# A change to a kernel

A Trainium2 kernel in Tile for eight cores. Each change is traced through the code before it is run; then its result is given, and at the end why.

## The inputs

From the reference program:

~~~python
kernel_name = 'mk_seq_preln_d1_jaxref_r4_102af7'
~~~

The reference program's inputs, by name, type and shape, before any split over the cores:

~~~text
L0_attn_x: bfloat16 [8, 512, 256]
L0_attn_qkv_w: bfloat16 [768, 256]
L0_attn_out_w: bfloat16 [256, 256]
L0_ffn_w1_w: bfloat16 [1024, 256]
L0_ffn_w1_s: bfloat16 [1024]
L0_ffn_w2_w: bfloat16 [1024, 256]
L0_ffn_w2_s: bfloat16 [1024]
L0_ffn_h1_w: bfloat16 [1024, 1024]
L0_ffn_h1_s: bfloat16 [1024]
L0_ffn_h2_w: bfloat16 [1024, 1024]
L0_ffn_h2_s: bfloat16 [1024]
L0_ffn_w3_w: bfloat16 [256, 1024]
L0_ffn_w3_s: bfloat16 [256]
~~~

## The kernel

This version passes the check below. Lines that stand in the diff are not repeated here, as marked.

~~~python
import numpy as np
import concourse.bass as bass
import concourse.tile as tile
# ... lines 4 to 9 stand in the diff
def input_shard_spec():
    return {
        "L0_attn_x": (ALL, None, None),
        "L0_ffn_w1_w": (ALL, None),
        "L0_ffn_w1_s": (ALL,),
        "L0_ffn_w2_w": (ALL, None),
        "L0_ffn_w2_s": (ALL,),
        "L0_ffn_h1_w": (ALL, None),
        "L0_ffn_h1_s": (ALL,),
        "L0_ffn_h2_w": (ALL, None),
        "L0_ffn_h2_s": (ALL,),
        "L0_ffn_w3_w": (None, ALL),
    }
def _constants():
    import ml_dtypes
    ident = np.eye(128, dtype=np.float32)
    perm = np.zeros((128, 256), np.float32)
    for h in range(8):
        for d in range(16):
            perm[16 * h + d, 32 * h + d] = 1.0
        for i in range(8):
            perm[16 * h + 2 * i + 1, 32 * h + 16 + 2 * i] = -1.0
            perm[16 * h + 2 * i, 32 * h + 16 + 2 * i + 1] = 1.0
    p = np.arange(128)
    jm = ((p[:, None] // 32 == p[None, :] // 32) & (p[:, None] % 16 == p[None, :] % 16)).astype(np.float32)
    diag = (p[:, None] <= p[None, :]).astype(np.float32)
    prev = (p[:, None] >= p[None, :]).astype(np.float32)
    prev0 = np.maximum(prev, (p[:, None] < 4).astype(np.float32))
    inv = (1.0 / np.float32(10000.0) ** (np.arange(0, 16, 2, dtype=np.float32) / np.float32(16))).astype(np.float32)
    ang = (np.arange(512, dtype=np.float32)[None, :] * inv[p % 8][:, None]).astype(np.float32)
    trig = np.where((p % 32 < 16)[:, None], np.cos(ang), np.sin(ang)).astype(np.float32)
    t, h = np.arange(4), np.arange(16)
    km = (4 * t[None, :, None] + p[:, None, None] // 32 == h[None, None, :]).astype(np.float32)
    km = np.repeat(km[..., None], 4, 3).reshape(128, 256)
# ... lines 44 to 50 stand in the diff
    out = outs[0]
    x = ins["L0_attn_x"]
    c1, c2 = _constants()
    c1_d = nc.inline_tensor(c1, name="const_first")
    c2_d = nc.inline_tensor(c2, name="const_second")
    groups = [list(range(8))]
    from contextlib import ExitStack
    with ExitStack() as es:
        sb = es.enter_context(tc.sbuf_pool(name="sb", bufs=1))
        wk = es.enter_context(tc.sbuf_pool(name="wk", bufs=2))
        pS = es.enter_context(tc.psum_pool(name="pS", bufs=2))
        pO = es.enter_context(tc.psum_pool(name="pO", bufs=2))
        pG = es.enter_context(tc.psum_pool(name="pG", bufs=2))
        def big(name):
            return pS.tile([128, 2, 512], F32, name=name, tag="s")
        def one(name, shape=(128, 512), dt=F32):
            return pG.tile(list(shape), dt, name=name, tag="g")
        def acc(name, shape=(128, 512), dt=F32):
            return pO.tile(list(shape), dt, name=name, tag="o")
# ... lines 70 to 141 stand in the diff
        hA = sb.tile([128, 8, 512], BF, name="hA")
        hB = sb.tile([128, 8, 512], BF, name="hB")
        hC = sb.tile([128, 8, 512], BF, name="hC")
        ob = sb.tile([128, 4, 256], BF, name="ob")
        send1 = sb.tile([128, 4, 128], BF, name="send1")
        send2 = sb.tile([128, 8, 128], BF, name="send2")
        send3 = sb.tile([128, 10, 128], BF, name="send3")
# ... lines 149 to 236 stand in the diff
            nc.tensor.matmul(ps[:], lhsT=sel, rhs=v1[:, 0, :, :].rearrange("p h d -> p (h d)"), start=True, stop=True)
            nc.vector.tensor_tensor(out=vg[:], in0=ps[:], in1=vmask, op=ALU.mult)
        def globals_p():
            ps = one("pg", (64, 256))
# ... lines 241 to 321 stand in the diff
                ps = big("ph")
                for j in range(2):
                    for kt in range(8):
                        nc.tensor.matmul(ps[:, j, 0:n], lhsT=ev[:, 2 * mp + j, kt, :], rhs=src[:, kt, tok], start=kt == 0, stop=kt == 7)
                nc.scalar.activation(out=dst[:, 2 * mp : 2 * mp + 2, tok], in_=ps[:, :, 0:n], func=ACT.Gelu)
        def last(hf):
            for t in (2 * hf, 2 * hf + 1):
                ps = one("pl", (128, 256))
                for kt in range(8):
# ... lines 331 to 353 stand in the diff
        layer(every3, hB, hC, slice(256, 512))
        last(1)
        allo = sb.tile([128, 8, 1024], BF, name="allo")
        with tc.collective(replica_groups=groups, shared_outs=[allo[:]], sems=1) as cc:
            inc = cc.remote_dma_broadcast_einops(allo[:], ob[:].rearrange("p a b -> p (a b)"), remote_sem=cc.sems[0], repeat="R p f -> S p R f")
            cc.wait_inc(cc.sems[0], inc, acquire=[allo[:]])
        for r in range(8):
            eng = nc.sync if r % 2 else nc.scalar
            eng.dma_start(out=out[r].rearrange("(t p) e -> p t e", p=128), in_=allo[:, r, :].rearrange("p (t e) -> p t e", t=4))
~~~

## The check

Each version is built for the chip and then run in the instruction-level simulator with its race detector on. The run must end, and the outputs must be finite and agree with the reference within bounds. A version can fail by a data race, a semaphore race, a deadlock, NaN or inf, wrong values, a read of memory that it has not written, or a refusal by the build. The simulator fills memory that was never written with NaN and refuses most reads of bytes that still belong to an earlier tile. Tile gives a tile its slot at its first write; tiles of one tag take their slots in the order in which the code first writes them, while other ready work may be reordered; a deadlock over slots is found when the kernel is built.

## Change 1, to the kernel above

~~~diff
--- before.py
+++ after.py
@@ -4,6 +4,8 @@
 from concourse import mybir
 BF = mybir.dt.bfloat16
 F32 = mybir.dt.float32
+I32 = mybir.dt.int32
+E = mybir.EngineType
 ACT = mybir.ActivationFunctionType
 ALU = mybir.AluOpType
 ALL = ("core_a", "core_b", "hbm")
@@ -44,7 +46,8 @@
     vm = np.repeat((p[:, None] // 4 == h[None, :]).astype(np.float32)[..., None], 17, 2).reshape(128, 272)
     sel = (p[:, None] == (np.arange(64) % 4)[None, :]).astype(np.float32)
     first = np.concatenate([ident, perm * 0.25, perm], 1)
-    second = np.concatenate([trig, jm, diag, prev0, diag, prev, diag, prev, diag, km, vm, sel], 1)
+    ones = np.ones((128, 128), np.float32)
+    second = np.concatenate([trig, jm, diag, prev0, diag, prev, diag, prev, diag, km, vm, sel, ones], 1)
     return first.astype(ml_dtypes.bfloat16), second.astype(ml_dtypes.bfloat16)
 def kernel(tc, ins, outs):
     nc = tc.nc
@@ -70,72 +73,59 @@
         k1 = sb.tile([128, 640], BF, name="k1")
         xt = sb.tile([128, 4, 256], BF, name="xt")
         wq = sb.tile([128, 6, 256], BF, name="wq")
-        k2 = sb.tile([128, c2.shape[1]], BF, name="k2")
+        k2 = sb.tile([128, 640], BF, name="k2")
+        k3 = sb.tile([128, c2.shape[1] - 640], BF, name="k3")
         w12 = sb.tile([128, 2, 256], BF, name="w12")
         h1n = sb.tile([128, 1024], BF, name="h1n")
         h2n = sb.tile([128, 1024], BF, name="h2n")
         w3n = sb.tile([128, 2, 128], BF, name="w3n")
-        scl = sb.tile([128, 6], BF, name="scl")
+        scl = sb.tile([128, 4], BF, name="scl")
+        scl3 = sb.tile([128, 2], BF, name="scl3")
         wo = sb.tile([128, 2, 256], BF, name="wo")
         xr = x[0].rearrange("(t p) e -> p t e", p=128)
         wqr = ins["L0_attn_qkv_w"].rearrange("(t p) e -> p t e", p=128)
         nc.sync.dma_start(out=xt[:, 0:2, :], in_=xr[:, 0:2, :])
         nc.scalar.dma_start(out=k1[:], in_=c1_d[:, :])
         nc.sync.dma_start(out=wq[:, 0:4, :], in_=wqr[:, 0:4, :])
-        nc.scalar.dma_start(out=k2[:, 0:640], in_=c2_d[:, 0:640])
+        nc.scalar.dma_start(out=k2[:], in_=c2_d[:, 0:640])
         nc.sync.dma_start(out=xt[:, 2:4, :], in_=xr[:, 2:4, :])
         nc.sync.dma_start(out=wq[:, 4:6, :], in_=wqr[:, 4:6, :])
+        for i, n in enumerate(["w1_s", "w2_s", "h1_s", "h2_s"]):
+            nc.gpsimd.dma_start(out=scl[:, i : i + 1], in_=ins["L0_ffn_" + n].rearrange("(p o) -> p o", o=1))
+        nc.sync.dma_start(out=k3[:], in_=c2_d[:, 640:])
         nc.sync.dma_start(out=w12[:, 0, :], in_=ins["L0_ffn_w1_w"][:, :])
         nc.sync.dma_start(out=w12[:, 1, :], in_=ins["L0_ffn_w2_w"][:, :])
-        nc.gpsimd.dma_start(out=h1n[:], in_=ins["L0_ffn_h1_w"][:, :])
-        for i, n in enumerate(["w1_s", "w2_s", "h1_s", "h2_s"]):
-            nc.gpsimd.dma_start(out=scl[:, i : i + 1], in_=ins["L0_ffn_" + n].rearrange("(p o) -> p o", o=1))
-        nc.sync.dma_start(out=k2[:, 640:], in_=c2_d[:, 640:])
+        nc.sync.dma_start(out=h1n[:], in_=ins["L0_ffn_h1_w"][:, :])
         nc.sync.dma_start(out=h2n[:], in_=ins["L0_ffn_h2_w"][:, :])
         nc.sync.dma_start(out=w3n[:], in_=ins["L0_ffn_w3_w"].rearrange("(t p) e -> p t e", p=128))
-        nc.sync.dma_start(out=scl[:, 4:6], in_=ins["L0_ffn_w3_s"].rearrange("(t p) -> p t", p=128))
+        nc.sync.dma_start(out=scl3[:], in_=ins["L0_ffn_w3_s"].rearrange("(t p) -> p t", p=128))
         nc.sync.dma_start(out=wo[:], in_=ins["L0_attn_out_w"].rearrange("(t p) e -> p t e", p=128))
         ident = k1[:, 0:128]
         perms = [k1[:, 128:384], k1[:, 384:640]]
         trig = k2[:, 0:512]
         jm = k2[:, 512:640]
-        maskA = k2[:, 640 : 640 + 384]
-        maskB = k2[:, 1024:1536]
-        kmask = k2[:, 1536:1792].rearrange("p (t h g) -> p t h g", t=4, h=16)
-        vmask = k2[0:64, 1792:2064]
-        sel = k2[:, 2064:2128]
+        maskA = k3[:, 0:384]
+        maskB = k3[:, 384:896]
+        kmask = k3[:, 896:1152].rearrange("p (t h g) -> p t h g", t=4, h=16)
+        vmask = k3[0:64, 1152:1424]
+        sel = k3[:, 1424:1488]
+        ones = k3[:, 1488:1616]
         halfc = sb.tile([128, 4], F32, name="halfc")
         nc.gpsimd.memset(halfc[:], -0.5)
-        def layernorm(src, dst, n):
-            st = wk.tile([128, n, 6], F32, name="st")
-            mv = wk.tile([128, n, 2], F32, name="mv")
-            rs = wk.tile([128, n], F32, name="rs")
-            for i in range(n):
-                nc.vector.bn_stats(out=st[:, i, :], in_=src(i))
-                nc.vector.bn_aggr(out=mv[:, i, :], in_=st[:, i, :])
-            nc.vector.tensor_scalar(out=rs[:], in0=mv[:, :, 1], scalar1=1e-5, scalar2=None, op0=ALU.add)
-            nc.gpsimd.tensor_tensor(out=rs[:], in0=rs[:], in1=halfc[:, 0:n], op=ALU.pow)
-            for i in range(n):
-                nc.vector.tensor_scalar(
-                    out=dst(i), in0=src(i), scalar1=mv[:, i, 0:1], scalar2=rs[:, i : i + 1],
-                    op0=ALU.subtract, op1=ALU.mult,
-                )
-        def transposes(ps, blocks):
-            for i, b in enumerate(blocks):
-                nc.tensor.transpose(ps[:, i, :], b, ident)
         wqT = sb.tile([128, 2, 2, 512], BF, name="wqT")
         wvT = sb.tile([128, 2, 256], BF, name="wvT")
         woT = sb.tile([128, 2, 256], BF, name="woT")
         xn = sb.tile([128, 4, 256], BF, name="xn")
-        xnT = sb.tile([128, 2, 512], BF, name="xnT")
+        xnT = [sb.tile([128, 2, 256], BF, name=f"xnT{i}") for i in range(2)]
         qT = sb.tile([128, 4, 512], BF, name="qT")
         kR = sb.tile([128, 4, 512], BF, name="kR")
         kT = sb.tile([128, 4, 512], BF, name="kT")
         v1 = sb.tile([128, 4, 16, 17], BF, name="v1")
-        nc.gpsimd.memset(v1[:, :, :, 16:17], 1.0)
         kg = sb.tile([128, 4, 16, 4], BF, name="kg")
         vg = sb.tile([64, 272], BF, name="vg")
         pgs = sb.tile([64, 256], BF, name="pgs")
+        on = sb.tile([128, 4, 256], BF, name="on")
+        rc = sb.tile([128, 4, 16], F32, name="rc")
         x2 = sb.tile([128, 4, 256], F32, name="x2")
         xn2 = sb.tile([128, 4, 256], BF, name="xn2")
         xn2T = sb.tile([128, 2, 512], BF, name="xn2T")
@@ -149,88 +139,122 @@
         every1 = sb.tile([128, 8, 4, 128], BF, name="every1")
         every2 = sb.tile([128, 8, 8, 128], BF, name="every2")
         every3 = sb.tile([128, 8, 10, 128], BF, name="every3")
-        sclf = sb.tile([128, 6], F32, name="sclf")
-        def attn_weights():
-            for qk in range(2):
-                ps = big("pw")
-                for kt in range(2):
-                    for fb in range(2):
-                        nc.tensor.matmul(
-                            ps[:, kt, fb * 256 : fb * 256 + 256], lhsT=wq[:, 2 * qk + fb, kt * 128 : kt * 128 + 128],
-                            rhs=perms[qk], start=True, stop=True,
-                        )
-                for kt in range(2):
-                    if qk == 0:
-                        nc.scalar.copy(out=wqT[:, qk, kt, :], in_=ps[:, kt, :])
-                    else:
-                        nc.vector.tensor_copy(out=wqT[:, qk, kt, :], in_=ps[:, kt, :])
+        sclf = sb.tile([128, 4], F32, name="sclf")
+        sclf3 = sb.tile([128, 2], F32, name="sclf3")
+        def stats(src, n, tag):
+            st = wk.tile([128, n, 6], F32, name="st", tag="st" + tag)
+            mv = wk.tile([128, n, 2], F32, name="mv", tag="mv" + tag)
+            rs = wk.tile([128, n], F32, name="rs", tag="rs" + tag)
+            for i in range(n):
+                nc.vector.bn_stats(out=st[:, i, :], in_=src(i))
+            for i in range(n):
+                nc.vector.bn_aggr(out=mv[:, i, :], in_=st[:, i, :])
+            nc.vector.tensor_scalar(out=rs[:], in0=mv[:, :, 1], scalar1=1e-5, scalar2=None, op0=ALU.add)
+            nc.gpsimd.tensor_tensor(out=rs[:], in0=rs[:], in1=halfc[:, 0:n], op=ALU.pow)
+            return mv, rs
+        def normalize(src, dst, mv, rs, n):
+            for i in range(n):
+                nc.vector.tensor_scalar(
+                    out=dst(i), in0=src(i), scalar1=mv[:, i, 0:1], scalar2=rs[:, i : i + 1],
+                    op0=ALU.subtract, op1=ALU.mult,
+                )
+        def transposes(ps, blocks):
+            for i, b in enumerate(blocks):
+                nc.tensor.transpose(ps[:, i, :], b, ident)
+        def qk_weights(qk):
+            ps = big("pw")
+            for kt in range(2):
+                for fb in range(2):
+                    nc.tensor.matmul(
+                        ps[:, kt, fb * 256 : fb * 256 + 256], lhsT=wq[:, 2 * qk + fb, kt * 128 : kt * 128 + 128],
+                        rhs=perms[qk], start=True, stop=True,
+                    )
+            return ps
+        def v_weights():
             ps = one("pwv", (128, 4, 128), BF)
             transposes(ps, [wq[:, 4 + fb, kt * 128 : kt * 128 + 128] for kt in range(2) for fb in range(2)])
             nc.scalar.copy(out=wvT[:].rearrange("p k (f c) -> p (k f) c", c=128), in_=ps[:])
-        def qkv_in(hf):
+        def x_transpose(hf):
             t0 = 2 * hf
-            tok = slice(256 * hf, 256 * hf + 256)
-            layernorm(lambda i: xt[:, t0 + i, :], lambda i: xn[:, t0 + i, :], 2)
             ps = one("pxT", (128, 4, 128), BF)
             transposes(ps, [xn[:, t0 + t, k * 128 : k * 128 + 128] for k in range(2) for t in range(2)])
-            nc.vector.tensor_copy(out=xnT[:, :, tok], in_=ps[:].rearrange("p (k t) c -> p k (t c)", k=2))
-        def qkv(hf):
+            nc.vector.tensor_copy(out=xnT[hf][:], in_=ps[:].rearrange("p (k t) c -> p k (t c)", k=2))
+        def rope(hf, qk, tp, ps):
+            tok = slice(256 * hf, 256 * hf + 256)
+            dst = kR if qk else qT
+            for j in range(2):
+                for kt in range(2):
+                    c = (2 * tp + j) * 128
+                    nc.tensor.matmul(ps[:, j, :], lhsT=wqT[:, qk, kt, c : c + 128], rhs=xnT[hf][:, kt, :],
+                                     start=kt == 0, stop=kt == 1)
+            nc.vector.tensor_tensor(out=dst[:, 2 * tp : 2 * tp + 2, tok], in0=ps,
+                                    in1=trig[:, tok].unsqueeze(1).to_broadcast([128, 2, 256]), op=ALU.mult)
+        def pair_sum(hf, tp):
+            tok = slice(256 * hf, 256 * hf + 256)
+            ps = one("pk", (128, 2, 256))
+            for j in range(2):
+                nc.tensor.matmul(ps[:, j, :], lhsT=jm, rhs=kR[:, 2 * tp + j, tok], start=True, stop=True)
+            nc.scalar.copy(out=kT[:, 2 * tp : 2 * tp + 2, tok], in_=ps[:])
+        def values(hf):
             t0 = 2 * hf
-            tok = slice(256 * hf, 256 * hf + 256)
-            trb = trig[:, tok].unsqueeze(1).to_broadcast([128, 2, 256])
-            for qk, dst in ((1, kR), (0, qT)):
-                ps = big("pqk")
-                pv = ps[:].rearrange("p a (j c) -> p a j c", j=2)
-                for tp in range(2):
-                    for j in range(2):
-                        for kt in range(2):
-                            c = (2 * tp + j) * 128
-                            nc.tensor.matmul(pv[:, tp, j, :], lhsT=wqT[:, qk, kt, c : c + 128], rhs=xnT[:, kt, tok],
-                                             start=kt == 0, stop=kt == 1)
-                    nc.vector.tensor_tensor(out=dst[:, 2 * tp : 2 * tp + 2, tok], in0=pv[:, tp, :, :], in1=trb, op=ALU.mult)
-            for tp in range(2):
-                ps = one("pk", (128, 2, 256))
-                for j in range(2):
-                    nc.tensor.matmul(ps[:, j, :], lhsT=jm, rhs=kR[:, 2 * tp + j, tok], start=True, stop=True)
-                nc.scalar.copy(out=kT[:, 2 * tp : 2 * tp + 2, tok], in_=ps[:])
             ps = one("pv", (128, 2, 256))
             for t in range(2):
                 for kt in range(2):
-                    nc.tensor.matmul(ps[:, t, :], lhsT=xnT[:, kt, (t0 + t) * 128 : (t0 + t) * 128 + 128], rhs=wvT[:, kt, :],
+                    nc.tensor.matmul(ps[:, t, :], lhsT=xnT[hf][:, kt, t * 128 : t * 128 + 128], rhs=wvT[:, kt, :],
                                      start=kt == 0, stop=kt == 1)
             nc.scalar.copy(out=v1[:, t0 : t0 + 2, :, 0:16], in_=ps[:].rearrange("p t (h d) -> p t h d", d=16))
-        def ffn_weights():
-            nc.vector.tensor_copy(out=sclf[:], in_=scl[:])
-            nc.vector.tensor_scalar(out=sclf[:, 1:2], in0=sclf[:, 1:2], scalar1=0.5, scalar2=None, op0=ALU.mult)
-            for i in range(2):
-                nc.vector.tensor_scalar(out=w12[:, i, :], in0=w12[:, i, :], scalar1=sclf[:, i : i + 1], scalar2=None, op0=ALU.mult)
-            nc.vector.tensor_scalar(out=h1n[:], in0=h1n[:], scalar1=sclf[:, 2:3], scalar2=None, op0=ALU.mult)
-            nc.vector.tensor_scalar(out=h2n[:], in0=h2n[:], scalar1=sclf[:, 3:4], scalar2=None, op0=ALU.mult)
-            for i in range(2):
-                nc.vector.tensor_scalar(out=w3n[:, i, :], in0=w3n[:, i, :], scalar1=sclf[:, 4 + i : 5 + i], scalar2=None, op0=ALU.mult)
-            ps = acc("pw1", (128, 4, 128), BF)
-            transposes(ps, [w12[:, i, k * 128 : k * 128 + 128] for i in range(2) for k in range(2)])
-            nc.scalar.copy(out=send1[:], in_=ps[:])
-            ps = acc("ph1", (128, 8, 128), BF)
-            transposes(ps, [h1n[:, k * 128 : k * 128 + 128] for k in range(8)])
-            nc.vector.tensor_copy(out=send2[:], in_=ps[:])
-            ps = acc("ph2", (128, 8, 128), BF)
-            transposes(ps, [h2n[:, k * 128 : k * 128 + 128] for k in range(8)])
-            nc.scalar.copy(out=send3[:, 0:8, :], in_=ps[:])
-            ps = acc("pw3", (128, 2, 128), BF)
-            transposes(ps, [w3n[:, i, :] for i in range(2)])
-            nc.vector.tensor_copy(out=send3[:, 8:10, :], in_=ps[:])
-            with tc.collective(replica_groups=groups, shared_outs=[every1[:], every2[:], every3[:]], sems=3) as cc:
-                incs = []
-                for i, (e, s) in enumerate([(every1, send1), (every2, send2), (every3, send3)]):
-                    incs.append(cc.remote_dma_broadcast_einops(
-                        e[:].rearrange("p r a b -> p r (a b)"), s[:].rearrange("p a b -> p (a b)"),
-                        remote_sem=cc.sems[i], repeat="R p f -> S p R f"))
-                for i, e in enumerate([every1, every2, every3]):
-                    cc.wait_inc(cc.sems[i], incs[i], acquire=[e[:]])
-            ps = acc("pwo", (128, 4, 128), BF)
-            transposes(ps, [wo[:, fb, kt * 128 : kt * 128 + 128] for kt in range(2) for fb in range(2)])
-            nc.scalar.copy(out=woT[:].rearrange("p k (f c) -> p (k f) c", c=128), in_=ps[:])
+        def shard_blocks(blocks, dst, eng):
+            ps = one("pwt", (128, len(blocks), 128), BF)
+            transposes(ps, blocks)
+            if eng is nc.scalar:
+                nc.scalar.copy(out=dst, in_=ps[:])
+            else:
+                eng.tensor_copy(out=dst, in_=ps[:])
+        def scale(dst, s, eng):
+            eng.tensor_scalar(out=dst, in0=dst, scalar1=s, scalar2=None, op0=ALU.mult)
+        S, P, O = {}, {}, {}
+        def scores(i):
+            hf, pi = divmod(i, 8)
+            hq, pr = divmod(pi, 2)
+            ps = S[i] = big("sc")
+            for a in range(2):
+                r = 2 * pr + a
+                kap = kT[32 * r : 32 * r + 32, hq, :]
+                qap = qT[32 * r : 32 * r + 32, hq, :]
+                s = ps[:, a, :]
+                if hf == 0:
+                    nc.tensor.matmul(s[:, 0:256], lhsT=kap[:, 0:128], rhs=qap[:, 0:256], start=True, stop=True)
+                    nc.tensor.matmul(s[:, 256:384], lhsT=kap[:, 128:256], rhs=qap[:, 128:256], start=True, stop=True)
+                else:
+                    nc.tensor.matmul(s[:, 0:128], lhsT=kap[:, 128:256], rhs=qap[:, 256:384], start=True, stop=True)
+                    nc.tensor.matmul(s[:, 128:384], lhsT=kap[:, 256:384], rhs=qap[:, 256:512], start=True, stop=True)
+                    nc.tensor.matmul(s[:, 384:512], lhsT=kap[:, 384:512], rhs=qap[:, 384:512], start=True, stop=True)
+        def exps(i):
+            n = 384 if i < 8 else 512
+            P[i] = wk.tile([128, 2, 512], BF, name="pT", tag="pT", bufs=5)
+            nc.scalar.activation(out=P[i][:, :, 0:n], in_=S[i][:, :, 0:n], func=ACT.Exp)
+        def mask(i, eng):
+            n = 384 if i < 8 else 512
+            m = maskA if i < 8 else maskB
+            eng.tensor_tensor(out=P[i][:, :, 0:n], in0=P[i][:, :, 0:n],
+                              in1=m.unsqueeze(1).to_broadcast([128, 2, n]), op=ALU.mult)
+        def weighted(i):
+            hf, pi = divmod(i, 8)
+            if pi == 0:
+                O[hf] = [acc(f"o{t}", (128, 16, 17)) for t in range(2)]
+                if hf == 1:
+                    for t in range(2):
+                        nc.tensor.matmul(O[1][t][:].rearrange("p h d -> p (h d)"), lhsT=pgs[:, 128 * t : 128 * t + 128],
+                                         rhs=vg[:], start=True, stop=False, skip_group_check=True)
+            if hf == 0:
+                uses = [(0, 0, 0, True, True), (1, 0, 1, True, False), (1, 1, 2, False, True)]
+            else:
+                uses = [(0, 1, 0, False, False), (0, 2, 1, False, True), (1, 2, 2, False, False), (1, 3, 3, False, True)]
+            for a in range(2):
+                h = 2 * pi + a
+                for t, kc, blk, st, sp in uses:
+                    nc.tensor.matmul(O[hf][t][:, h, :], lhsT=P[i][:, a, blk * 128 : blk * 128 + 128], rhs=v1[:, kc, h, :],
+                                     start=st, stop=sp, skip_group_check=True)
         def globals_kv():
             nc.vector.tensor_tensor(out=kg[:], in0=kT[:, :, 0:4].unsqueeze(2).to_broadcast([128, 4, 16, 4]), in1=kmask, op=ALU.mult)
             ps = one("pvg", (64, 272))
@@ -241,81 +265,57 @@
             for t in range(4):
                 nc.tensor.matmul(ps[:], lhsT=kg[:, t, :, :].rearrange("p h g -> p (h g)"), rhs=qT[:, t, 256:512], start=t == 0, stop=t == 3)
             nc.scalar.activation(out=pgs[:], in_=ps[:], func=ACT.Exp)
-        def attention(hf):
-            nb = 3 if hf == 0 else 4
-            mask = maskA if hf == 0 else maskB
-            o = [acc(f"o{t}", (128, 16, 17)) for t in range(2)]
-            if hf == 1:
-                for t in range(2):
-                    nc.tensor.matmul(o[t][:].rearrange("p h d -> p (h d)"), lhsT=pgs[:, 128 * t : 128 * t + 128],
-                                     rhs=vg[:], start=True, stop=False, skip_group_check=True)
-            for hq in range(4):
-                for pr in range(2):
-                    ps = big("sc")
-                    for a in range(2):
-                        r = 2 * pr + a
-                        rows = slice(32 * r, 32 * r + 32)
-                        kap = kT[rows, hq, :]
-                        qap = qT[rows, hq, :]
-                        s = ps[:, a, :]
-                        if hf == 0:
-                            nc.tensor.matmul(s[:, 0:256], lhsT=kap[:, 0:128], rhs=qap[:, 0:256], start=True, stop=True)
-                            nc.tensor.matmul(s[:, 256:384], lhsT=kap[:, 128:256], rhs=qap[:, 128:256], start=True, stop=True)
-                        else:
-                            nc.tensor.matmul(s[:, 0:128], lhsT=kap[:, 128:256], rhs=qap[:, 256:384], start=True, stop=True)
-                            nc.tensor.matmul(s[:, 128:384], lhsT=kap[:, 256:384], rhs=qap[:, 256:512], start=True, stop=True)
-                            nc.tensor.matmul(s[:, 384:512], lhsT=kap[:, 384:512], rhs=qap[:, 384:512], start=True, stop=True)
-                    pt = wk.tile([128, 2, 512], BF, name="pT", tag="pT", bufs=4)
-                    nc.scalar.activation(out=pt[:, :, 0 : nb * 128], in_=ps[:, :, 0 : nb * 128], func=ACT.Exp)
-                    eng = nc.vector if (2 * hq + pr) % 4 != 2 else nc.gpsimd
-                    eng.tensor_tensor(out=pt[:, :, 0 : nb * 128], in0=pt[:, :, 0 : nb * 128],
-                                      in1=mask.unsqueeze(1).to_broadcast([128, 2, nb * 128]), op=ALU.mult)
-                    if hf == 0:
-                        uses = [(0, 0, 0, True, True), (1, 0, 1, True, False), (1, 1, 2, False, True)]
-                    else:
-                        uses = [(0, 1, 0, False, False), (0, 2, 1, False, True), (1, 2, 2, False, False), (1, 3, 3, False, True)]
-                    for a in range(2):
-                        h = 4 * hq + 2 * pr + a
-                        for t, kc, blk, st, sp in uses:
-                            nc.tensor.matmul(o[t][:, h, :], lhsT=pt[:, a, blk * 128 : blk * 128 + 128], rhs=v1[:, kc, h, :],
-                                             start=st, stop=sp, skip_group_check=True)
-            on = wk.tile([128, 2, 256], BF, name="on")
-            rc = wk.tile([128, 2, 16], F32, name="rc")
+        def divide(hf):
             for t in range(2):
-                nc.vector.reciprocal(out=rc[:, t, :], in_=o[t][:, :, 16])
+                g = 2 * hf + t
+                nc.vector.reciprocal(out=rc[:, g, :], in_=O[hf][t][:, :, 16])
                 nc.vector.tensor_tensor(
-                    out=on[:, t, :].rearrange("p (h d) -> p h d", d=16), in0=o[t][:, :, 0:16],
-                    in1=rc[:, t, :].unsqueeze(2).to_broadcast([128, 16, 16]), op=ALU.mult)
-            return on
-        def post(hf, on):
+                    out=on[:, g, :].rearrange("p (h d) -> p h d", d=16), in0=O[hf][t][:, :, 0:16],
+                    in1=rc[:, g, :].unsqueeze(2).to_broadcast([128, 16, 16]), op=ALU.mult)
+        oT = [sb.tile([128, 2, 2, 128], BF, name=f"oT{i}") for i in range(2)]
+        LN2 = {}
+        def post_a(hf):
+            ps = one("poT", (128, 4, 128), BF)
+            transposes(ps, [on[:, 2 * hf + t, k * 128 : k * 128 + 128] for t in range(2) for k in range(2)])
+            nc.vector.tensor_copy(out=oT[hf][:].rearrange("p t k c -> p (t k) c"), in_=ps[:])
+        def post_b(hf):
             t0 = 2 * hf
-            oT = wk.tile([128, 2, 2, 128], BF, name="oT")
-            ps = one("poT", (128, 4, 128), BF)
-            transposes(ps, [on[:, t, k * 128 : k * 128 + 128] for t in range(2) for k in range(2)])
-            nc.vector.tensor_copy(out=oT[:].rearrange("p t k c -> p (t k) c"), in_=ps[:])
             ps = one("py", (128, 2, 256))
             for t in range(2):
                 for k in range(2):
-                    nc.tensor.matmul(ps[:, t, :], lhsT=oT[:, t, k, :], rhs=woT[:, k, :], start=k == 0, stop=k == 1)
+                    nc.tensor.matmul(ps[:, t, :], lhsT=oT[hf][:, t, k, :], rhs=woT[:, k, :], start=k == 0, stop=k == 1)
             nc.vector.tensor_tensor(out=x2[:, t0 : t0 + 2, :], in0=ps[:], in1=xt[:, t0 : t0 + 2, :], op=ALU.add)
-            layernorm(lambda i: x2[:, t0 + i, :], lambda i: xn2[:, t0 + i, :], 2)
+            LN2[hf] = stats(lambda i: x2[:, t0 + i, :], 2, "p")
+        def post_c(hf):
+            t0 = 2 * hf
+            normalize(lambda i: x2[:, t0 + i, :], lambda i: xn2[:, t0 + i, :], *LN2[hf], 2)
+        def post_d(hf):
+            t0 = 2 * hf
             ps = one("px2", (128, 4, 128), BF)
             transposes(ps, [xn2[:, t0 + t, k * 128 : k * 128 + 128] for k in range(2) for t in range(2)])
             nc.scalar.copy(out=xn2T[:, :, 256 * hf : 256 * hf + 256], in_=ps[:].rearrange("p (k t) c -> p k (t c)", k=2))
-        def stage1(hf, alloc):
+        ZG = {}
+        def gate_mm(hf, mp, alloc):
             tok = slice(256 * hf, 256 * hf + 256)
-            for mp in range(4):
-                z, g = alloc("z"), alloc("gg")
-                for dst, which in ((z, 0), (g, 1)):
-                    for j in range(2):
-                        for kt in range(2):
-                            nc.tensor.matmul(dst[:, j, :], lhsT=every1[:, 2 * mp + j, 2 * which + kt, :], rhs=xn2T[:, kt, tok],
-                                             start=kt == 0, stop=kt == 1)
-                th = wk.tile([128, 2, 256], BF, name="th")
-                u = wk.tile([128, 2, 256], F32, name="u")
-                nc.scalar.activation(out=th[:], in_=z, func=ACT.Tanh, scale=0.5)
-                nc.vector.scalar_tensor_tensor(out=u[:], in0=th[:], scalar=1.0, in1=z, op0=ALU.add, op1=ALU.mult)
-                nc.vector.tensor_tensor(out=hA[:, 2 * mp : 2 * mp + 2, tok], in0=u[:], in1=g, op=ALU.mult)
+            z, g = ZG[hf, mp] = alloc()
+            for dst, which in ((z, 0), (g, 1)):
+                for j in range(2):
+                    for kt in range(2):
+                        nc.tensor.matmul(dst[:, j, :], lhsT=every1[:, 2 * mp + j, 2 * which + kt, :], rhs=xn2T[:, kt, tok],
+                                         start=kt == 0, stop=kt == 1)
+        def gate(hf, mp):
+            tok = slice(256 * hf, 256 * hf + 256)
+            z, g = ZG[hf, mp]
+            th = wk.tile([128, 2, 256], BF, name="th")
+            u = wk.tile([128, 2, 256], F32, name="u")
+            nc.scalar.activation(out=th[:], in_=z, func=ACT.Tanh, scale=0.5)
+            nc.vector.scalar_tensor_tensor(out=u[:], in0=th[:], scalar=1.0, in1=z, op0=ALU.add, op1=ALU.mult)
+            nc.vector.tensor_tensor(out=hA[:, 2 * mp : 2 * mp + 2, tok], in0=u[:], in1=g, op=ALU.mult)
+        def small_zg():
+            return [one(n, (128, 2, 256))[:] for n in ("z", "gg")]
+        def big_zg():
+            t = big("zg")
+            return [t[:, i, :].rearrange("p (a b) -> p a b", a=2) for i in range(2)]
         def layer(ev, src, dst, tok):
             n = tok.stop - tok.start
             for mp in range(4):
@@ -331,23 +331,163 @@
                     nc.tensor.matmul(ps[:], lhsT=hC[:, kt, 128 * t : 128 * t + 128],
                                      rhs=every3[:, kt, 8:10, :].rearrange("p a b -> p (a b)"), start=kt == 0, stop=kt == 7)
                 nc.vector.tensor_tensor(out=ob[:, t, :], in0=ps[:], in1=x2[:, t, :], op=ALU.add)
-        qkv_in(0)
-        attn_weights()
-        qkv(0)
-        qkv_in(1)
-        qkv(1)
-        globals_kv()
-        ffn_weights()
-        on = attention(0)
-        globals_p()
-        post(0, on)
-        stage1(0, lambda n: one(n, (128, 2, 256))[:])
-        on = attention(1)
-        post(1, on)
-        def from_big(n):
-            t = big(n)
-            return t[:, 0, :].rearrange("p (a b) -> p a b", a=2)
-        stage1(1, from_big)
+        def check_sums():
+            cnt = sb.tile([128, 1], I32, name="cnt")
+            le = wk.tile([128, 64], F32, name="le")
+            ok = wk.tile([128, 64], BF, name="ok")
+            r = rc[:].rearrange("p t h -> p (t h)")
+            nc.vector.tensor_scalar(out=le[:], in0=r, scalar1=1e24, scalar2=None, op0=ALU.is_le)
+            nc.vector.scalar_tensor_tensor(out=ok[:], in0=r, scalar=1e-24, in1=le[:], op0=ALU.is_ge, op1=ALU.mult)
+            ps = one("pc", (128, 64))
+            nc.tensor.matmul(ps[:], lhsT=ones, rhs=ok[:], start=True, stop=True)
+            with nc.allow_low_precision("counts up to 8192"):
+                nc.vector.tensor_reduce(out=cnt[:], in_=ps[:], op=ALU.add, axis=mybir.AxisListType.X)
+            return nc.values_load(cnt[0:1, 0:1], min_val=0, max_val=8192)
+        def redo():
+            with tc.For_i(0, 4, 1) as i:
+                kS = wk.tile([128, 512], BF, name="kS", bufs=1)
+                qS = wk.tile([128, 512], BF, name="qS", bufs=1)
+                vS = wk.tile([128, 4, 68], BF, name="vS", bufs=1)
+                oS = wk.tile([128, 4, 64], BF, name="oS", bufs=1)
+                nc.vector.tensor_copy(out=kS[:].unsqueeze(1), in_=kT[:, bass.ds(i, 1), :])
+                nc.vector.tensor_copy(out=qS[:].unsqueeze(1), in_=qT[:, bass.ds(i, 1), :])
+                nc.vector.tensor_copy(out=vS[:], in_=v1[:].rearrange("p t h d -> p t (h d)")[:, :, bass.ds(i * 68, 68)])
+                for r in range(4):
+                    rows = slice(32 * r, 32 * r + 32)
+                    for t in range(4):
+                        n = 128 * (t + 1)
+                        sp = big("sq")
+                        nc.tensor.matmul(sp[:, 0, 0:n], lhsT=qS[rows, 128 * t : 128 * t + 128], rhs=kS[rows, 0:n], start=True, stop=True)
+                        sm = wk.tile([128, 512], F32, name="sm")
+                        nc.vector.tensor_copy(out=sm[:, 0:n], in_=sp[:, 0, 0:n])
+                        nc.gpsimd.affine_select(out=sm[:, 0:n], in_=sm[:, 0:n], compare_op=ALU.is_ge, fill=-1e30,
+                                                base=128 * t, channel_multiplier=1, pattern=[[-1, n]])
+                        if t:
+                            nc.gpsimd.affine_select(out=sm[:, 4:n], in_=sm[:, 4:n], compare_op=ALU.is_ge, fill=-1e30,
+                                                    base=4 - 128 * t + 128, channel_multiplier=-1, pattern=[[1, n - 4]])
+                        mx = wk.tile([128, 1], F32, name="mx")
+                        nc.vector.tensor_reduce(out=mx[:], in_=sm[:, 0:n], op=ALU.max, axis=mybir.AxisListType.X)
+                        nc.vector.tensor_scalar(out=mx[:], in0=mx[:], scalar1=-1.0, scalar2=None, op0=ALU.mult)
+                        pb = wk.tile([128, 512], BF, name="pb")
+                        nc.scalar.activation(out=pb[:, 0:n], in_=sm[:, 0:n], func=ACT.Exp, bias=mx[:], scale=1.0)
+                        tp = one("pbT", (128, 4, 128), BF)
+                        transposes(tp, [pb[:, 128 * c : 128 * c + 128] for c in range(t + 1)])
+                        pq = wk.tile([128, 4, 128], BF, name="pq")
+                        nc.vector.tensor_copy(out=pq[:, 0 : t + 1, :], in_=tp[:, 0 : t + 1, :])
+                        op = acc("op", (128, 17))
+                        for c in range(t + 1):
+                            nc.tensor.matmul(op[:], lhsT=pq[:, c, :], rhs=vS[:, c, 17 * r : 17 * r + 17], start=c == 0, stop=c == t)
+                        iv = wk.tile([128, 1], F32, name="iv")
+                        nc.vector.reciprocal(out=iv[:], in_=op[:, 16:17])
+                        nc.vector.tensor_scalar(out=oS[:, t, 16 * r : 16 * r + 16], in0=op[:, 0:16], scalar1=iv[:], scalar2=None, op0=ALU.mult)
+                nc.vector.tensor_copy(out=on[:, :, bass.ds(i * 64, 64)], in_=oS[:])
+            for hf in range(2):
+                post_a(hf)
+                post_b(hf)
+                post_c(hf)
+                post_d(hf)
+            for mp in range(4):
+                gate_mm(0, mp, small_zg)
+                gate(0, mp)
+        order = es.enter_context(tc.manual_schedule(engines={E.PE, E.Activation, E.DVE, E.Pool}))
+        ln = stats(lambda i: xt[:, i, :], 2, "a")
+        nc.gpsimd.memset(v1[:, :, :, 16:17], 1.0)
+        pk = qk_weights(1)
+        nc.scalar.copy(out=wqT[:, 1, 0, :], in_=pk[:, 0, :])
+        nc.scalar.copy(out=wqT[:, 1, 1, :], in_=pk[:, 1, :])
+        ln_b = stats(lambda i: xt[:, 2 + i, :], 2, "b")
+        normalize(lambda i: xt[:, i, :], lambda i: xn[:, i, :], *ln, 2)
+        x_transpose(0)
+        pq_ = qk_weights(0)
+        nc.scalar.copy(out=wqT[:, 0, 0, :], in_=pq_[:, 0, :])
+        nc.vector.tensor_copy(out=wqT[:, 0, 1, :], in_=pq_[:, 1, :])
+        kb, qb = big("pqk"), big("pqk")
+        kb = kb[:].rearrange("p a (j c) -> p a j c", j=2)
+        qb = qb[:].rearrange("p a (j c) -> p a j c", j=2)
+        rope(0, 1, 0, kb[:, 0])
+        rope(0, 0, 0, qb[:, 0])
+        pair_sum(0, 0)
+        rope(0, 1, 1, kb[:, 1])
+        rope(0, 0, 1, qb[:, 1])
+        v_weights()
+        pair_sum(0, 1)
+        normalize(lambda i: xt[:, 2 + i, :], lambda i: xn[:, 2 + i, :], *ln_b, 2)
+        values(0)
+        def prep_scales():
+            nc.vector.tensor_copy(out=sclf[:], in_=scl[:])
+            nc.vector.tensor_scalar(out=sclf[:, 1:2], in0=sclf[:, 1:2], scalar1=0.5, scalar2=None, op0=ALU.mult)
+            nc.vector.tensor_copy(out=sclf3[:], in_=scl3[:])
+            for i in range(2):
+                scale(w12[:, i, :], sclf[:, i : i + 1], nc.vector)
+        def send_12():
+            shard_blocks([w12[:, i, k * 128 : k * 128 + 128] for i in range(2) for k in range(2)], send1[:], nc.scalar)
+        def pool_scales():
+            scale(h1n[:], sclf[:, 2:3], nc.gpsimd)
+            for i in range(2):
+                scale(w3n[:, i, :], sclf3[:, i : i + 1], nc.gpsimd)
+            scale(h2n[:], sclf[:, 3:4], nc.gpsimd)
+        def gate_all(hf, mp, alloc):
+            gate_mm(hf, mp, alloc)
+            gate(hf, mp)
+        def open_sends():
+            with tc.collective(replica_groups=groups, shared_outs=[every1[:], every2[:], every3[:]], sems=3) as cc:
+                incs = []
+                for i, (e, s) in enumerate([(every1, send1), (every2, send2), (every3, send3)]):
+                    incs.append(cc.remote_dma_broadcast_einops(
+                        e[:].rearrange("p r a b -> p r (a b)"), s[:].rearrange("p a b -> p (a b)"),
+                        remote_sem=cc.sems[i], repeat="R p f -> S p R f"))
+                for i, e in enumerate([every1, every2, every3]):
+                    cc.wait_inc(cc.sems[i], incs[i], acquire=[e[:]])
+        fill = {
+            0: [prep_scales, lambda: x_transpose(1)],
+            1: [lambda: rope(1, 1, 0, one("pr", (128, 2, 256))[:]), pool_scales],
+            2: [lambda: rope(1, 0, 0, one("pr", (128, 2, 256))[:]), lambda: pair_sum(1, 0)],
+            3: [lambda: rope(1, 1, 1, one("pr", (128, 2, 256))[:]), send_12],
+            4: [lambda: rope(1, 0, 1, one("pr", (128, 2, 256))[:]), lambda: pair_sum(1, 1)],
+            5: [lambda: values(1), globals_kv],
+            6: [lambda: shard_blocks([h1n[:, k * 128 : k * 128 + 128] for k in range(8)], send2[:], nc.vector), globals_p],
+            7: [lambda: shard_blocks([h2n[:, k * 128 : k * 128 + 128] for k in range(8)], send3[:, 0:8, :], nc.scalar)],
+            8: [lambda: shard_blocks([w3n[:, i, :] for i in range(2)], send3[:, 8:10, :], nc.vector), open_sends,
+                lambda: shard_blocks([wo[:, fb, kt * 128 : kt * 128 + 128] for kt in range(2) for fb in range(2)],
+                                     woT[:].rearrange("p k (f c) -> p (k f) c", c=128), nc.scalar)],
+            9: [lambda: post_a(0)],
+            10: [lambda: post_b(0)],
+            11: [lambda: post_c(0), lambda: post_d(0)],
+            13: [lambda: gate_all(0, 0, small_zg)],
+            15: [lambda: gate_all(0, 1, small_zg)],
+        }
+        on_pool = {10, 13}
+        scores(0)
+        exps(0)
+        scores(1)
+        exps(1)
+        for i in range(16):
+            if i + 2 < 16:
+                scores(i + 2)
+            if i >= 1:
+                weighted(i - 1)
+            mask(i, nc.gpsimd if i in on_pool else nc.vector)
+            if i + 2 < 16:
+                exps(i + 2)
+            if i == 8:
+                divide(0)
+            for f in fill.get(i, []):
+                f()
+        weighted(15)
+        divide(1)
+        post_a(1)
+        gate_mm(0, 2, big_zg)
+        post_b(1)
+        gate(0, 2)
+        safe = check_sums()
+        post_c(1)
+        gate_mm(0, 3, big_zg)
+        post_d(1)
+        gate(0, 3)
+        with tc.If(safe != 8192):
+            redo()
+        for mp in range(4):
+            gate_all(1, mp, big_zg)
         layer(every2, hA, hB, slice(0, 512))
         layer(every3, hB, hC, slice(0, 256))
         last(0)
~~~

### Trace

1. The diff in order.
 - Names `I32` and `E`. A block `ones` is appended to `c2`.
 - `k2` is split into `k2` (640 columns) and `k3`; `scl` into `scl` (4) and `scl3` (2). Loads are reordered.
 - `xnT` becomes two tiles; `on` and `rc` move to `sb`; the layernorm splits into `stats` and `normalize`.
 - `qkv`, `attention`, `post` and `stage1` are cut into small functions. The FFN transposes move from tag "o" to tag "g".
 - `pT` goes from 4 to 5 buffers.
 - `check_sums`, `redo`, `tc.If` and `tc.For_i` are new.
 - `tc.manual_schedule` on PE, Activation, DVE and Pool is new, with a hand-written order.

2. Constants. Widths of `second`: trig 512, jm 128, seven masks 896, km 256, vm 272, sel 64, ones 128; total 2256. `k3` therefore has 1616 columns. Old offsets minus 640 give maskA 0, maskB 384, kmask 896, vmask 1152, sel 1424 and ones 1488:1616. All match the new slices, and two DMAs fill columns 0:640 and 640:. No column is left unwritten.

3. Scales. `scl[:, 0:4]` is filled by four DMAs and `scl3` by one. `prep_scales` copies both to fp32 and halves column 1, as the old code did. Pool uses `sclf[:, 2:3]`, `sclf[:, 3:4]` and `sclf3` in `pool_scales` at trip 1, after `prep_scales` at trip 0. All operands are in SBUF, so the Trainium skill's rule that GpSimd cannot touch PSUM is kept. The masks given to Pool at trips 10 and 13 use `P[i]` and maskB, also SBUF.

4. PSUM budget. pS is 2 x 2 banks, pO 2 x 1 and pG 2 x 1: eight in all. "pwt" with eight bf16 blocks is 8*128*2 = 2048 bytes, one bank. "pr" is 2*256*4 = 2048 bytes. Nothing exceeds its slot.

5. Tag "s" under a fixed order. Does any first write wait on a release issued later on its own path? The tiles are pk, pq_, kb, qb, S0, S1, and so on. pk is drained by two ACT copies, pq_ by ACT and DVE, both before kb and qb. kb and qb each receive their halves through `rope(0, *, 0)` and `rope(0, *, 1)`, both read before `scores(0)`. At trip i, `scores(i+2)` needs the slot of S[i], freed by `exps(i)`, which trip i-2 (or the prologue) issued. Trip 0: S2 needs exps(0). Trip 13: S15 needs exps(13), issued at trip 11. After the loop, zg(0,2) takes S14's slot and zg(0,3) takes S15's, both drained. No cycle.

6. Tag "o". O[0] is first written in `weighted(0)` at trip 1, and `weighted(7)` is at trip 8. `divide(0)` follows in trip 8. O[1] starts in `weighted(8)` at trip 9, after that release. It is drained by `divide(1)`. Moving the FFN transposes to "g" removes them from this tag, where an open pair would have blocked them.

7. Tag "g". Every user writes one tile and drains it in the same function, except `small_zg`, which takes two. `gate_all` issues `gate` directly after `gate_mm`, so both slots free. "pc" is read by the reduce at once.

8. pT with five slots. `exps(i+2)` needs the slot of P[i-3], released by `weighted(i-3)`, issued at trip i-2. At i = 13, P15 needs P10, whose `weighted(10)` is at trip 11. Ordered. For half 0 only 384 columns are written and blocks 0 to 2 read, so no unwritten column enters a matmul.

9. Producer before consumer.
 - `scores(8)` is issued at trip 6 and reads kT 128:512 and qT 256:512. These come from rope(1) and pair_sum(1), at trips 1 to 4.
 - `weighted(8)` at trip 9 needs v1 chunks 1 to 3 (`values(1)`, trip 5), vg (trip 5) and pgs (trip 6). The v1 ones column is set by Pool before the loop.
 - `x_transpose(1)` at trip 0 follows the second `normalize`.
 - woT is written at trip 8 and read at trip 10.
 - every1 is acquired at trip 8 and read at trip 13.

10. Collective. send1 is written at trip 3, send2 at 6, and send3 blocks 0:8 at 7 and 8:10 at 8. `open_sends` follows in the fill list. Could an in-order engine wait before its own sends? The sends are written before the three `wait_inc` calls, each with its own `cc.sems[i]`, and the same order runs on every core. No core needs a peer's later work.

11. Accumulation bits. `rope` puts two groups in one bank, j = 0 then j = 1; the second start clears bits only after the first group has ended. `gate_mm` and `pair_sum` do the same. `weighted` into tile t=1 opens head h with block 1 and next adds block 2 before any other start in that bank; in half 1 no head uses start, since the vg matmul set the bits of all 272 columns. Sums stay right.

12. Row tiles. The two `a` values of `scores` use different 32-row groups but separate banks, `ps[:, 0]` and `ps[:, 1]`. The skill's hazard of different row tiles in one bank is not met. The DVE reads of kb bank 0 run beside PE writes of another bank.

13. `check_sums`. `rc` holds four groups of 16, all written by `divide(0)` and `divide(1)`. `ok` is 0 or 1; the ones matmul gives 128 per column, and 64 columns give 8192. The count is exact in fp32 and goes to int32 under `allow_low_precision`. `safe != 8192` is false unless a reciprocal leaves 1e-24 to 1e24, so ordinary data skip `redo`.

14. `redo` still has to build. Shapes: 17*4 = 68 columns of v per quad, `on` 64 columns, `kS` rows 32r. The select terms give key <= query and key >= query-128, columns 0:4 exempt. PSUM tiles are drained in each trip. Pool works on `sm` in SBUF only. Whether the builder takes `If` and `For_i` under `manual_schedule` is not settled by printed lines.

15. Space. every1 to every3 are 44 KiB, the h tiles 24, allo 16, and the rest roughly 80 with wk; this is far below about 208 KiB.

16. Forecast. No certain fault appears. The riskiest new access is the O[1] pair's first write under the fixed order, closed by `if i == 8: divide(0)` ahead of `weighted(8)`. The residual risk is control flow inside the manual order. A pass is expected.

Verdict before the run: it passes the check (chance of passing: 73 in 100).

### Result

The version passed the check.

## Why change 1 passed

A near version deadlocked:

~~~text
concourse.bass_interp.DeadlockException: Deadlock detected!
Tile py_713 (needed by I-714, InstMatmult from kernel.py::286) is waiting for a slot of tag 'g' of pool 'pG' (bufs=2); all of that tag's slots are held by gg_704, z_703.
If the tiles on a line above must be live at the same time, raise bufs= for their tag or give some of them another tag.
Core 0, ins I-715, InstMatmult from kernel.py::286 deadlocked waiting for instruction I-714, InstMatmult from kernel.py::286 to start in instruction I-715
Core 0, ins I-716, InstMatmult from kernel.py::286 deadlocked waiting for instruction I-715, InstMatmult from kernel.py::286 to start in instruction I-716
[cut]
~~~

From that version to this one:

~~~diff
--- before.py
+++ after.py
@@ -465,4 +465,6 @@
             if i + 2 < 16:
                 scores(i + 2)
+            if i >= 1:
+                weighted(i - 1)
             mask(i, nc.gpsimd if i in on_pool else nc.vector)
             if i + 2 < 16:
@@ -472,15 +474,13 @@
             for f in fill.get(i, []):
                 f()
-            if i >= 1:
-                weighted(i - 1)
         weighted(15)
         divide(1)
         post_a(1)
-        gate_mm(0, 2, small_zg)
+        gate_mm(0, 2, big_zg)
         post_b(1)
         gate(0, 2)
         safe = check_sums()
         post_c(1)
-        gate_mm(0, 3, small_zg)
+        gate_mm(0, 3, big_zg)
         post_d(1)
         gate(0, 3)
~~~

The place that could most easily break is the tail after the loop. There `gate_mm(0, 2, ...)` fills `z` and `g` in PSUM, `post_b(1)` runs before `gate(0, 2)` reads them, and engine order is fixed by `tc.manual_schedule`.

In the near version `small_zg` took both from tag "g". The message says so: `py_713` waits for a slot, and `gg_704, z_703` hold them all. `py` is written by `post_b(1)`'s matmul. The holders are released only after `gate(0, 2)`, whose DVE operations come after `post_b(1)`'s add into `x2` on the same fixed DVE order. That add needs `py`. This DVE link is read from the code; the message names only the tile wait and the PE instructions queued behind it.

The passing version has `gate_mm(0, 2, big_zg)`. `z` and `g` become two banks of one tile of tag "s", whose earlier holder `exps` has already drained. Tag "g" stays free for `py`, and `gate_mm(0, 3, big_zg)` does the same ahead of `post_d(1)`'s "px2". The deciding rule comes from the message: a tag's slots cannot all be held when another tile of it must be written first. The near version gave no program, so nothing reached a chip.

`weighted(i - 1)` also moved. At its old place it would follow `divide(0)` in trip 8; that fault was not run.

The trace in hindsight. The forecast was right. Steps 5 and 7 carry it: step 5 gives zg(0,2) and zg(0,3) the drained slots of S14 and S15, and step 7 notes that `small_zg` takes two tiles. Neither asks what lies between `gate_mm(0, 2, big_zg)` and `gate(0, 2)`, so the danger that the near version met was passed by. Step 16 chose the O[1] pair instead; step 6 closes that one correctly.

Step 15 is false in "the rest roughly 80": the remaining sb and wk tiles recount to about 91 KiB, making about 175 KiB in all, still below about 208.

Step 9 is false in two sources: `kT` columns 128:256 come from `pair_sum(0, ...)` and `v1` chunk 1 from `values(0)`, not from the half-1 calls. Both are issued before the loop, so its conclusion holds.

The pass settles step 14's doubt that the builder takes `If` and `For_i` under `manual_schedule`. It does not show that the arm of `redo` executed.

To carry over. When a hand-fixed engine order splits a producer of several PSUM tiles from its consumer, list every tile of the same tag that is first written between them, and check that a slot is free without the consumer having run.
